# A change to a kernel

A Trainium2 kernel in raw Bass. Each change is traced through the code before it is run; then its result is given, and at the end why.

## The inputs

From the reference program:

~~~python
kernel_name = 'mk_early_fusion_d1_tok_img1024_r4_d589b7'
~~~

The reference program's inputs, by name, type and shape:

~~~text
x: float32 [32, 96, 96, 3]
txt: float32 [32, 128, 256]
L0_tok_W: float32 [256, 768]
L0_tok_b: float32 [256]
L0_attn_W_Q: float32 [256, 256]
L0_attn_W_K: float32 [256, 256]
L0_attn_W_V: float32 [256, 256]
L0_ffn_g_info: float32 [12, 2, 256]
L0_ffn_W_qkv: float32 [256, 768]
L0_ffn_W_proj: float32 [256, 256]
L0_ffn_b_proj: float32 [256]
~~~

## The kernel

This version passes the check below. Parts that the changes do not touch are left out, as marked.

~~~python
from contextlib import ExitStack
import concourse.bass as bass
from concourse import mybir
F32 = mybir.dt.float32
F16 = mybir.dt.float16
ALU = mybir.AluOpType
ACT = mybir.ActivationFunctionType
AX_X = mybir.AxisListType.X
B, D = 32, 256
NTOK, NTXT = 36, 128
T = NTOK + NTXT
PATCH = 768
H, DH, REG = 16, 16, 5
P = 128
TAIL = T - P
GAP = 64
PT = GAP + TAIL
NPAIR = B // 2
TQ = T + REG
QTAIL = TQ - P
KC = D // P
NE = B * NTOK // P
KE = PATCH // P
# ... lines 24 to 27 left out
KPAD = 192
# ... lines 29 to 32 left out
def need(eng, sem, count):
    if not isinstance(count, int) or count > 0:
        eng.wait_ge(sem, count)
def upto(count, most):
    return min(count, most) if isinstance(count, int) else count
def run_steps(eng, stages, first, loop_from, loop_to, last, unroll):
    def one(step, t, u):
        for lag, total, emit in stages:
            if t is None:
                n = step - lag
                if 0 <= n < total:
                    emit(n, n % unroll, n // unroll)
            else:
                emit(t * unroll + (u - lag), (u - lag) % unroll, t + (u - lag) // unroll)
    for step in range(first, loop_from):
        one(step, None, 0)
    with eng.Fori(loop_from // unroll, loop_to // unroll) as t:
        for u in range(unroll):
            one(None, t, u)
    for step in range(loop_to, last):
        one(step, None, 0)
def fusion_program(nc, xt, txt, w_tok, b_tok, a_wqt, a_wkt, a_wv, f_wqkv, f_wqt, f_g, f_wp, f_bp, consts, consts16, out):
# ... lines 55 to 61 left out
    with ExitStack() as whole:
# ... lines 63 to 69 left out
        wv2 = sb("wv2", [P, KC, D])
        wp = sb("wp", [P, KC, D])
        bp = sb("bp", [P, D])
        ident = con[:, C_ID:C_ID + P]
# ... lines 74 to 77 left out
def first_phase(nc, keep, scratch, xt, txt, w_tok, b_tok, a_wqt, a_wkt, a_wv, f_wqkv, f_wqt, f_g, f_wp, f_bp, consts):
    con, ident16, ident, h0, ht, x2t, wv2, wp, bp = keep
    with ExitStack() as ctx:
# ... lines 81 to 141 left out
        with nc.Block() as block:
            @block.sync
            def _(sp):
# ... lines 145 to 149 left out
                for dst, src in ((wqt, a_wqt), (wkt, a_wkt), (wv, a_wv)):
                    sp.dma_start(dst[:, :, :], src).then_inc(ld_w1, 16)
                sp.dma_start(wqk2[:, :, :], f_wqkv[:, :, 0:2 * D]).then_inc(ld_w2, 16)
                sp.dma_start(wv2[:, :, :], f_wqkv[:, :, 2 * D:3 * D]).then_inc(ld_w2, 16)
                sp.dma_start(wqt2[:, :, :], f_wqt).then_inc(ld_w2, 16)
                sp.dma_start(gcol[:, :], f_g).then_inc(ld_w2, 16)
                sp.dma_start(wp[:, :, :], f_wp).then_inc(ld_w2, 16)
# ... lines 157 to 176 left out
                def store_q(n, k, half):
                    sp.wait_ge(s["q_dup"], 2 * n + 2)
                    for i, src in enumerate((qh, ql)):
                        for c in range(KC):
                            dst = scratch["q"][c * 8:c * 8 + 8, i, :, :, :].rearrange("h d b t -> h d (b t)")
                            sp.dma_start(dst[:, :, bass.ds(n * 2 * TQ, 2 * TQ)],
                                         src[k][:, c, :, :].rearrange("p b t -> p (b t)")).then_inc(st_q[k], 16)
                def store_k(n, k, half):
                    sp.wait_ge(s["k_lo"], n + 1)
                    for i, src in enumerate((kh, kl)):
                        for c in range(KC):
                            dst = scratch["k"][c * 8:c * 8 + 8, i, :, :, :].rearrange("h d b t -> h d (b t)")
                            sp.dma_start(dst[:, :, bass.ds(n * 2 * T, 2 * T)], src[k][:, c, :]).then_inc(st_k[k], 16)
                def store_sim(n, k, half):
                    sp.wait_ge(s["sim_evac"], n + 1)
                    sp.sem_inc(s["sp_turn"], 1)
                    for i in range(2):
                        sp.dma_start(scratch["sim"][i, :, bass.ds(n * 2 * T, 2 * T)],
                                     ss[k][32 * (1 - i):32 * (1 - i) + H, :]).then_inc(st_s[k], 16)
                run_steps(sp, [(-1, NPAIR, load_h), (4, NPAIR, store_q), (4, NPAIR, store_k), (4, NPAIR, store_sim)],
                          -1, 6, 14, NS, 2)
                for j in range(2):
                    sp.wait_ge(st_q[j], 64 * NPAIR // 2)
                    sp.wait_ge(st_k[j], 64 * NPAIR // 2)
                    sp.wait_ge(st_s[j], 32 * NPAIR // 2)
            @block.gpsimd
            def _(pool):
# ... lines 204 to 211 left out
                def rstd(mv, ve, rs, i):
                    def emit(n, k, half):
                        pool.wait_ge(s[f"mv{i}_done"], (n + 1) * 3)
                        pool.sem_inc(s["pool_turn"], 1)
                        pool.tensor_scalar(ve[:, :], mv[:, :, 1], EPS, 1.0, ALU.add, ALU.mult).then_inc(s[f"ve{i}_done"], 1)
                        pool.wait_ge(s[f"ve{i}_done"], n + 1)
                        pool.tensor_tensor(rs[:, :], ve[:, :], mhalf[:, :], ALU.pow).then_inc(s[f"rs{i}_done"], 1)
                        pool.wait_ge(s[f"rs{i}_done"], n + 1)
                    return emit
                def register_copies(n, k, half):
                    pool.wait_ge(s["q_lo"], n + 1)
                    pool.sem_inc(s["pool_turn"], 1)
                    for i, t in enumerate((qh[k], ql[k])):
                        t3 = t[:, :, :, :].rearrange("p c b t -> p (c b) t")
                        pool.tensor_copy(t3[:, :, T:TQ], t3[:, :, 0:REG]).then_inc(s["q_dup"], 1)
                        pool.wait_ge(s["q_dup"], 2 * n + i + 1)
                        pool.sem_inc(s["pool_turn"], 1)
# ... lines 229 to 231 left out
            def _(pe):
                pe.wait_ge(ld_w0, 48)
                for n in range(NE):
# ... lines 235 to 237 left out
                    for c in range(KE):
                        mm = pe.matmul(pP[:, n % 2, 0:D], xi[n % 3][:, c, :], wt[:, c, :], start=(c == 0), stop=(c == KE - 1))
                    mm.then_inc(s["e_done"], 1)
                pe.wait_ge(ld_w1, 48)
                for i in range(KC):
                    for c in range(KC):
                        mm = pe.matmul(pV[:, 0, i * D:(i + 1) * D], wqt[:, c, i * P:(i + 1) * P], wkt[:, c, :],
                                       start=(c == 0), stop=(c == KC - 1))
                mm.then_inc(s["wqk_done"], 1)
# ... lines 247 to 249 left out
                for i in range(KC):
                    for c in range(KC):
                        mm = pe.matmul(pS[:, i * H:(i + 1) * H], wqt2[:, c, i * P:(i + 1) * P], gblk[:, c, :],
                                       start=(c == 0), stop=(c == KC - 1))
                mm.then_inc(s["wg_done"], 1)
# ... lines 255 to 257 left out
                def transpose_in(x, done):
                    for c in range(KC):
                        for j in range(3):
                            w = PT if j == 2 else P
                            mm = pe.transpose(pT[:, c, j * P:j * P + w], x[0:w, j, c * P:(c + 1) * P], ident[0:w, 0:w])
                    mm.then_inc(s[done], 1)
                def t1(n, k, half):
                    pe.wait_ge(s["x1_ready"], 3 * n + 3)
                    need(pe, s["x2t_ready"], (n - 2) * 2)
                    transpose_in(x1, "t1_done")
                def t2(n, k, half):
                    pe.wait_ge(s["x2_ready"], 3 * n + 3)
# ... lines 270 to 276 stand in the diff
                            mm = pe.matmul(pP[:, m, 0:2 * T], wqk[:, c, m * P:(m + 1) * P],
                                           x1t[k][:, c, :, :].rearrange("p b t -> p (b t)"), start=(c == 0), stop=(c == KC - 1))
                    mm.then_inc(s["qt_done"], 1)
                def rows_by(lhs, rhs, done):
                    for b in range(2):
                        for c in range(KC):
                            pe.matmul(pV[:, 0, b * D:(b + 1) * D], lhs(b, c, 0, P), rhs(c), start=(c == 0), stop=(c == KC - 1))
                    for b in range(2):
                        w = GAP if b == 0 else TAIL
                        for c in range(KC):
# ... lines 287 to 292 stand in the diff
                def scores(n, k, half):
                    pe.wait_ge(s["qt_ready"], n + 1)
                    need(pe, s["sm_done"], 3 * n)
                    flat = x1t[k][:, :, :, :].rearrange("p c b t -> p c (b t)")
                    for b in range(2):
# ... lines 298 to 300 left out
                    for b in range(2):
                        w = GAP if b == 0 else TAIL
                        for c in range(KC):
                            mm = pe.matmul(pS[GAP * b:GAP * b + w, 2 * P:2 * P + T], qt[:, c, b * T + P:b * T + P + w],
                                           flat[:, c, b * T:b * T + T], start=(c == 0), stop=(c == KC - 1))
                    mm.then_inc(s["s_done"], 1)
                def ptrans(n, k, half):
                    pe.wait_ge(s["p_ready"], 5 * n + 5)
                    need(pe, s["sim_evac"], n - 1)
                    for b in range(2):
                        pe.transpose(pR[:, b * P:(b + 1) * P], p0[:, b, :], ident)
                    pe.transpose(pR[:, 2 * P:2 * P + PT], p2[0:PT, 0:P], ident[0:PT, 0:PT])
                    pe.transpose(pR[0:PT, 2 * P + PT:2 * P + 2 * PT], p2[0:PT, P:P + PT], ident[0:PT, 0:PT]).then_inc(s["pt_done"], 1)
                def context(n, k, half):
                    pe.wait_ge(s["pts_ready"], (n + 1) * 2)
                    need(pe, s["v_ready"], upto((n + 2) * 2, 2 * NPAIR))
                    for b in range(2):
                        pe.matmul(pV[:, 0, b * D:(b + 1) * D], pts[:, b * P:(b + 1) * P], v0[k][:, b, :], start=True, stop=True)
                    for b in range(2):
                        w = GAP if b == 0 else TAIL
                        pe.matmul(pV[GAP * b:GAP * b + w, 1, 0:D], pts[:, 2 * P + GAP * b:2 * P + GAP * b + w], v0[k][:, b, :],
                                  start=True, stop=False, skip_group_check=True)
                    pe.matmul(pV[0:PT, 1, 0:D], ptt[0:PT, :], vt[k][0:PT, :], start=False, stop=True,
                              skip_group_check=True).then_inc(s["pv_done"], 1)
                def qk_columns(n, col, done):
                    for m in range(KC):
                        for c in range(KC):
                            mm = pe.matmul(pP[:, m, 0:2 * T], wqk2[:, c, col + m * P:col + (m + 1) * P],
                                           x2t[:, c, bass.ds(n * 2 * T, 2 * T)], start=(c == 0), stop=(c == KC - 1))
                    mm.then_inc(s[done], 1)
                def qcols(n, k, half):
                    pe.wait_ge(s["x2t_ready"], (n + 1) * 2)
                    need(pe, s["qt_ready"], upto(n + 3, NPAIR))
                    qk_columns(n, 0, "q_done")
                def kcols(n, k, half):
                    pe.wait_ge(s["q_lo"], n + 1)
                    qk_columns(n, D, "k_done")
                def simparts(n, k, half):
                    pe.wait_ge(s["q_hi"], 2 * n + 2)
                    need(pe, s["pts_ready"], upto((n + 2) * 2, 2 * NPAIR))
                    for c in range(KC):
                        pe.matmul(pR[32:64, 0:2 * T], con[:, C_OB + 32 * c:C_OB + 32 * c + 32], qsq[:, c, :],
                                  start=(c == 0), stop=(c == KC - 1), skip_group_check=True)
# ... lines 344 to 351 stand in the diff
                act.wait_ge(s["wqk_done"], 1)
                nc.scalar.activation(wqk[:, :, :].rearrange("p c d -> p (c d)"), pV[:, 0, :], ACT.Copy, scale=1.0 / 16.0).then_inc(s["wqk_ready"], 1)
                def exps(n, k, half):
                    act.wait_ge(s["nm_ready"], n + 1)
                    need(act, s["pt_done"], n)
# ... lines 357 to 359 left out
                    nc.scalar.activation(p2[0:PT, 0:P], sm[0:PT, 2 * P:3 * P], ACT.Exp, bias=nm[0:PT, 2:3],
                                         accum_out=su[0:PT, 2:3]).then_inc(s["p_ready"], 1)
                    for b in range(2):
                        r = slice(GAP * b, GAP * b + (GAP if b == 0 else TAIL))
                        nc.scalar.activation(p2[r, P + GAP * b:P + GAP * b + TAIL], sm[r, 3 * P:2 * P + T], ACT.Exp, bias=nm[r, 2:3],
                                             accum_out=su[r, 3:4]).then_inc(s["p_ready"], 1)
                def qt_copy(n, k, half):
                    act.wait_ge(s["qt_done"], n + 1)
                    need(act, s["s_done"], n)
                    nc.scalar.activation(qt[:, :, :], pP[:, :, 0:2 * T], ACT.Copy).then_inc(s["qt_ready"], 1)
                def v_copy(n, k, half):
                    act.wait_ge(s["v_done"], n + 1)
                    nc.scalar.activation(v0[k][:, :, :].rearrange("p b d -> p (b d)"), pV[:, 0, :], ACT.Copy).then_inc(s["v_ready"], 1)
                    nc.scalar.activation(vt[k][0:PT, :], pV[0:PT, 1, 0:D], ACT.Copy).then_inc(s["v_ready"], 1)
                def x1t_copy(n, k, half):
                    act.wait_ge(s["t1_done"], n + 1)
                    need(act, s["s_done"], n - 1)
                    nc.scalar.activation(x1t[k][:, :, :, 0:P], pT[:, :, 0:2 * P].rearrange("p c (b t) -> p c b t", b=2),
                                         ACT.Copy).then_inc(s["x1t_ready"], 1)
                    nc.scalar.activation(x1t[k][:, :, :, P:T],
                                         pT[:, :, 2 * P:3 * P].rearrange("p c (b t) -> p c b t", b=2)[:, :, :, 0:TAIL],
                                         ACT.Copy).then_inc(s["x1t_ready"], 1)
                def q_high(n, k, half):
                    act.wait_ge(s["q_done"], n + 1)
                    need(act, st_q[k], half * 64)
                    need(act, s["sim_done"], n)
                    q4 = pP[:, :, 0:2 * T].rearrange("p c (b t) -> p c b t", b=2)
                    nc.scalar.activation(qsq[:, :, :], pP[:, :, 0:2 * T], ACT.Square).then_inc(s["q_hi"], 1)
                    nc.scalar.activation(qh[k][:, :, :, 0:T], q4, ACT.Copy, scale=0.25).then_inc(s["q_hi"], 1)
                def k_high(n, k, half):
                    act.wait_ge(s["k_done"], n + 1)
                    need(act, st_k[k], half * 64)
                    nc.scalar.activation(kh[k][:, :, :], pP[:, :, 0:2 * T], ACT.Copy).then_inc(s["k_hi"], 1)
                def sim_copy(n, k, half):
# ... lines 394 to 400 stand in the diff
                dve.wait_ge(ld_w0, 48)
                dve.tensor_copy(ident16[:, :], ident).then_inc(s["id16_ready"], 1)
                for n in range(NE):
                    dve.wait_ge(s["e_done"], n + 1)
                    if n >= 3:
                        dve.wait_ge(st_he[n % 3], 16 * (n // 3))
                    dve.tensor_tensor(he[n % 3][:, :], pP[:, n % 2, 0:D], bt[:, :], ALU.add).then_inc(s["e_evac"], 1)
# ... lines 408 to 414 left out
                for c in range(KC):
                    dve.tensor_scalar(gblk[:, c, :], con[:, C_OB + 32 * c:C_OB + 32 * c + H], gn[:, c:c + 1], None,
# ... lines 417 to 419 left out
                dve.tensor_copy(wg[:, :, 0:H], pS[:, 0:KC * H].rearrange("p (c h) -> p c h", c=KC)).then_inc(s["wg_ready"], 1)
                def rows(n, j):
                    return h0[:, bass.ds(n * 2 + j, 1), :].rearrange("p a d -> p (a d)") if j < 2 else \
                        ht[0:PT, bass.ds(n, 1), :].rearrange("p a d -> p (a d)")
                def width(j):
                    return PT if j == 2 else P
                def stats(n, st, mv, i):
                    dve.sem_inc(s["dve_turn"], 1)
# ... lines 428 to 430 left out
                    dve.sem_inc(s["dve_turn"], 1)
# ... lines 432 to 438 left out
                def stats1(n, k, half):
                    dve.wait_ge(ld_h[k], half * 96 + 96)
                    stats(n, st1, mv1, 1)
                def norm1(n, k, half):
# ... lines 443 to 445 left out
                def masks(n, k, half):
                    dve.wait_ge(s["s_done"], n + 1)
                    need(dve, s["p_ready"], 5 * n)
                    dve.sem_inc(s["dve_turn"], 1)
                    for j, (c0, w, c) in enumerate(((0, P, C_M0), (P, P, C_M0), (2 * P, T, C_MT))):
                        r = width(j)
                        dve.tensor_tensor_reduce(sm[0:r, c0:c0 + w], pS[0:r, c0:c0 + w], con[0:r, c:c + w], 1.0, -3e38,
                                                 ALU.add, ALU.max, mx[0:r, j:j + 1]).then_inc(s["sm_done"], 1)
                    dve.wait_ge(s["sm_done"], 3 * n + 3)
                    dve.tensor_scalar(nm[:, :], mx[:, :], -1.0, None, ALU.mult).then_inc(s["nm_ready"], 1)
                def sums(n, k, half):
                    dve.wait_ge(s["p_ready"], 5 * n + 5)
                    dve.tensor_tensor(su[0:PT, 2:3], su[0:PT, 2:3], su[0:PT, 3:4], ALU.add).then_inc(s["sum_added"], 1)
                    dve.wait_ge(s["sum_added"], n + 1)
                    dve.reciprocal(rsum[:, :], su[:, 0:3]).then_inc(s["rsum_ready"], 1)
                def pts_copy(n, k, half):
                    dve.wait_ge(s["pt_done"], n + 1)
                    need(dve, s["pv_done"], n)
                    dve.tensor_copy(pts[:, :], pR[:, 0:2 * P + PT]).then_inc(s["pts_ready"], 1)
                    dve.tensor_copy(ptt[0:PT, :], pR[0:PT, 2 * P + PT:2 * P + 2 * PT]).then_inc(s["pts_ready"], 1)
                def h1_stats2(n, k, half):
                    dve.wait_ge(s["pv_done"], n + 1)
                    dve.wait_ge(s["rsum_ready"], n + 1)
                    for j in range(3):
                        r = width(j)
                        src = pV[:, 0, j * D:(j + 1) * D] if j < 2 else pV[0:PT, 1, 0:D]
                        dve.scalar_tensor_tensor(out=rows(n, j), in0=src, scalar=rsum[0:r, j:j + 1], in1=rows(n, j),
                                                 op0=ALU.mult, op1=ALU.add).then_inc(s["h1_done"], 1)
                    dve.wait_ge(s["h1_done"], 3 * n + 3)
                    stats(n, st2, mv2, 2)
                def norm2(n, k, half):
                    dve.wait_ge(s["rs2_done"], n + 1)
                    need(dve, s["t2_done"], n)
                    normalise(n, x2, mv2, rs2, "x2_ready")
                def x2t_copy(n, k, half):
# ... lines 481 to 483 left out
                    dve.tensor_copy(pair[:, :, :, P:T],
                                    pT[:, :, 2 * P:3 * P].rearrange("p c (b t) -> p c b t", b=2)[:, :, :, 0:TAIL]).then_inc(s["x2t_ready"], 1)
                def q_low(n, k, half):
                    dve.wait_ge(s["q_hi"], 2 * n + 2)
                    q4 = pP[:, :, 0:2 * T].rearrange("p c (b t) -> p c b t", b=2)
                    dve.scalar_tensor_tensor(out=ql[k][:, :, :, 0:T], in0=q4, scalar=0.25, in1=qh[k][:, :, :, 0:T],
                                             op0=ALU.mult, op1=ALU.subtract).then_inc(s["q_lo"], 1)
# ... lines 491 to 498 stand in the diff
    with ExitStack() as ctx:
        def sb(name, shape, dt=F32):
            return ctx.enter_context(nc.sbuf_tensor(name, shape, dt))
        def sem(name):
            return ctx.enter_context(nc.semaphore(name))
        sq = sb("sq", [P, H, QUARTER])
        num = sb("num", [P, H, QUARTER])
        nrm = sb("nrm", [P, H * QUARTER])
        rec = sb("rec", [P, H * QUARTER])
        cos = sb("cos", [P, H, QUARTER])
# ... lines 509 to 521 left out
        ps = ctx.enter_context(nc.psum_tensor("ps_class", [P, 512], F32))
# ... lines 523 to 525 left out
        with nc.Block() as block:
            @block.sync
            def _(sp):
                for i, dst in enumerate((sq, num)):
                    sp.dma_start(dst[:, :, :], scratch["sim"][i, :, :].rearrange("h (p t) -> p h t", t=QUARTER)).then_inc(ld, 16)
# ... lines 531 to 538 left out
            def _(pe):
                pe.wait_ge(dve_step, 8)
                pe.transpose(ps[0:2, 0:P], ext[:, :], ident).then_inc(ext_t, 1)
# ... lines 542 to 544 left out
            def _(dve):
# ... lines 546 to 572 left out
                dve.scalar_tensor_tensor(out=cn[:, :], in0=ca[:, :], scalar=-1.0, in1=nreg, op0=ALU.mult, op1=ALU.add).then_inc(dve_step, 1)
# ... lines 574 to 580 left out
def second_phase(nc, keep, scratch, consts16, out):
    con, ident16, ident, h0, ht, x2t, wv2, wp, bp = keep
    with ExitStack() as ctx:
# ... lines 584 to 589 left out
        QW = H * TQ + 32
        qs = [sb(f"qs{j}", [P, QW], F16) for j in range(4)]
        ks = [sb(f"ks{j}", [P, H, KPAD], F16) for j in range(4)]
# ... lines 593 to 596 left out
        em = sb("em", [P, H, TQ])
        et = sb("et", [P, H // 2, TQ])
        xc = [sb(f"xc{j}", [P, KC, 2 * T]) for j in range(2)]
        vm = [sb(f"vm{j}", [P, H, 32]) for j in range(4)]
        vt = [sb(f"vt2_{j}", [P, H, 32]) for j in range(4)]
        os_ = sb("os", [P, 4, TQ])
        rd = sb("rd", [P, 2, H])
        on = sb("on", [P, 2, D])
        OFW = KC * TQ + 24
        of = [sb(f"of{j}", [P, OFW]) for j in range(2)]
        hb = sb("hb", [P, 3, D])
        ot = [sb(f"ot{j}", [P, 3, D]) for j in range(2)]
        pA = [ps(f"pA{j}", [P, 512]) for j in range(2)]
        pB = [ps(f"pB{j}", [P, 512]) for j in range(2)]
        pO = ps("pO", [P, 2, 512])
# ... lines 612 to 618 stand in the diff
        ld_shift = [sem(f"ld_shift{j}") for j in range(4)]
        ld_xc = [sem(f"ld_xc{j}") for j in range(2)]
        st_out = [sem(f"st_out{j}") for j in range(2)]
        def q_head(j, rows, h, c0, w):
            return qs[j][0:rows, h * TQ + c0:h * TQ + c0 + w]
# ... lines 624 to 628 left out
        def tiles(group):
# ... lines 630 to 632 left out
            return [(4 * g + 2 * i + j, GAP * j, i) for i in range(2) for j in range(2)]
        def pair_of(n, half, k):
            return half * 2 + k // 2
        with nc.Block() as block:
            @block.gpsimd
            def _(pool):
                blank = []
                for j in range(4):
                    blank += [(qs[j][64:P, :], 0.0), (qs[j][0:64, H * TQ:QW], 0.0), (ks[j][:, :, :], 0.0),
                              (vm[j][:, :, 16:32], 1.0), (vt[j][:, :, :], 0.0)]
                blank += [(of[j][:, KC * TQ:OFW], 0.0) for j in range(2)]
                for j in range(4):
                    v4 = vt[j][:, :, :].rearrange("p (g e) c -> p g e c", e=2)
                    blank += [(v4[GAP * e:GAP * e + TAIL, :, e, 16:17], 1.0) for e in range(2)]
# ... lines 647 to 649 left out
                def biased(n, k, half):
# ... lines 651 to 654 left out
                    pool.tensor_tensor(hb[:, 0:2, :], h0[:, bass.ds(p * 2, 2), :], bp[:, :].rearrange("p (a d) -> p a d", a=1).broadcast_to([P, 2, D]),
                                       ALU.add).then_inc(s["hb_ready"], 1)
                    pool.wait_ge(s["hb_ready"], 2 * p + 1)
                    pool.tensor_tensor(hb[0:PT, 2, :], ht[0:PT, bass.ds(p, 1), :].rearrange("p a d -> p (a d)"), bp[0:PT, :],
                                       ALU.add).then_inc(s["hb_ready"], 1)
                run_steps(pool, [(3, B, biased)], 2, *LOOP, NSTEP, 4)
            @block.sync
            def _(sp):
                sp.wait_ge(s["set_up"], SETUP + 8)
                for j in range(4):
                    q3 = qs[j][:, 0:H * TQ].rearrange("p (h t) -> p h t", h=H)
                    sp.dma_start(q3[65:66, :, T:TQ], consts16[0:1, 0:H * REG].rearrange("o (h t) -> o h t", h=H)).then_inc(ld_set, 16)
                    sp.dma_start(ks[j][SHIFT_ROW:P, :, 0:T], consts16[1:2, 0:H * T].rearrange("o (h t) -> o h t", h=H)).then_inc(ld_set, 16)
                def load_stack(n, k, half):
# ... lines 669 to 678 left out
                    for i, dst in enumerate((q3[64:66, :, 0:T], ks[k][64:66, :, 0:T])):
                        row = scratch["cls"][2 * i:2 * i + 2, bass.ds(n * T, T)].rearrange("r (a t) -> r a t", a=1)
                        sp.dma_start(dst, row.broadcast_to([2, H, T])).then_inc(ld_stack[k], 16)
                def load_xc(n, k, half):
# ... lines 683 to 686 left out
                    sp.dma_start(xc[k // 2][:, :, :], x2t[:, :, bass.ds(p * 2 * T, 2 * T)]).then_inc(ld_xc[k // 2], 16)
                def load_shift(n, k, half):
                    sp.wait_ge(s["mt_evac"], 2 * n + 2)
# ... lines 690 to 692 left out
                    for e in range(2):
                        sp.dma_start(q4[SHIFT_ROW:P, :, e, P:TQ], mrt[k % 2][:, GAP * e:GAP * e + QTAIL]).then_inc(ld_shift[k], 16)
                def store_out(n, k, half):
# ... lines 696 to 698 left out
                    pp = k // 2
                    sp.wait_ge(s["out_ready"], 3 * p + 3)
                    sp.dma_start(out[bass.ds(p * 2, 2), 0:P, :].rearrange("b t d -> t b d"), ot[pp][:, 0:2, :]).then_inc(st_out[pp], 16)
                    for b in range(2):
                        sp.dma_start(out[bass.ds(p * 2 + b, 1), P:T, :].rearrange("b t d -> t (b d)"),
                                     ot[pp][GAP * b:GAP * b + TAIL, 2, :]).then_inc(st_out[pp], 16)
                run_steps(sp, [(-1, B, load_stack), (0, B, load_xc), (1, B, load_shift), (3, B, store_out)], -1, 4, 28, NSTEP, 4)
                for j in range(2):
                    sp.wait_ge(st_out[j], 48 * NPAIR // 2)
            @block.tensor
            def _(pe):
                pe.wait_ge(ld_set, 128)
                pe.wait_ge(s["set_up"], SETUP + 8)
                def logits(pD, group, n, k, rows, shifted):
                    for h, at, slot in tiles(group):
                        if shifted:
                            lhs = ks[k][:, h, P:KPAD] if group[0] else ks[k][:, h, 0:P]
                            rhs = q_head(k, P, h, 0, TQ)
                        else:
                            lhs = q_head(k, rows, h, P, GAP) if group[0] else q_head(k, rows, h, 0, P)
                            rhs = ks[k][0:rows, h, 0:T]
                        w = TQ if shifted else T
                        m = GAP if group[0] else P
                        mm = pe.matmul(pD[at:at + m, slot * w:(slot + 1) * w], lhs, rhs, start=True, stop=True)
                    return mm
                def a_group(i):
                    def emit(n, k, half):
                        if i == 0:
                            pe.wait_ge(ld_stack[k], half * 112 + 112)
                        need(pe, s["a_max"], NG * n + i - 1)
                        logits(pA[i % 2], GROUPS[i], n, k, SHIFT_ROW, False).then_inc(s["a_done"], 1)
                    return emit
                def b_group(i):
                    def emit(n, k, half):
                        if i == 0:
                            pe.wait_ge(ld_shift[k], half * 48 + 48)
                        need(pe, s["e_ready"], NG * n + i - 1)
                        logits(pB[i % 2], GROUPS[i], n, k, P, True).then_inc(s["b_done"], 1)
                    return emit
# ... lines 738 to 746 stand in the diff
                            dst = pO[32 * q:32 * q + 32, a // 2, (a % 2) * TQ:(a % 2 + 1) * TQ]
                            pe.matmul(dst, vm[k][:, h, :], em[:, h, :], start=True, stop=False, skip_group_check=True)
                        for q in range(4):
                            h = 4 * a + q
                            dst = pO[32 * q:32 * q + 32, a // 2, (a % 2) * TQ:(a % 2 + 1) * TQ]
                            mm = pe.matmul(dst, vt[k][:, h, :], et[:, h // 2, :], start=False, stop=True, skip_group_check=True)
                        mm.then_inc(s["pv_done"], 1)
                    return emit
# ... lines 755 to 774 stand in the diff
                def c2(n, k, half):
                    pe.wait_ge(s["on_ready"], 2 * n + 2)
                    for c in range(KC):
# ... lines 778 to 807 stand in the diff
            def _(act):
                act.wait_ge(s["set_up"], SETUP + 8)
                def mt_copy(n, k, half):
                    act.wait_ge(s["mt_done"], n + 1)
                    if not isinstance(n, int) or n >= 2:
# ... lines 813 to 839 stand in the diff
                        act.wait_ge(s["b_done"], NG * n + i + 1)
                        need(act, s["pv_done"], 4 * (n - 1) + i // 3 + 1)
# ... lines 842 to 848 stand in the diff
                dve.wait_ge(s["set_up"], SETUP + 8)
                def a_max(i):
                    tail, g = GROUPS[i]
                    def emit(n, k, half):
                        dve.wait_ge(s["a_done"], NG * n + i + 1)
                        c0 = 16 + 2 * g if tail else 2 * g
                        dve.tensor_reduce(mx[k % 2][:, c0:c0 + 2], pA[i % 2][:, 0:2 * T].rearrange("p (a t) -> p a t", t=T),
                                          AX_X, ALU.max).then_inc(s["a_max"], 1)
                    return emit
                def negate(n, k, half):
# ... lines 859 to 893 stand in the diff
    r = np.arange(P)
    c[:, C_ID:C_ID + P] = np.eye(P)
    c[:, C_M0:C_M0 + P] = np.where(r[None, :] <= r[:, None], 0.0, MASKED)
    query = np.where(r < TAIL, P + r, np.where(r >= GAP, P + r - GAP, T))
    c[:, C_MT:C_MT + T] = np.where(np.arange(T)[None, :] <= query[:, None], 0.0, MASKED)
    c[:, C_BB:C_BB + P] = r[:, None] // DH == r[None, :] // DH
    for k in range(KC):
        c[:, C_OB + 32 * k:C_OB + 32 * k + H] = (k * P + r[:, None]) // DH == np.arange(H)[None, :]
# ... lines 902 to 906 left out
    c[:, C_HALF + 1] = np.where((r >= TAIL) & (r < QTAIL), 0.5, 1.0)
    c16 = np.zeros((2, H * T), np.float16)
    c16[0, 0:H * REG] = CLASS
# ... lines 910 to 944 left out
~~~

## The check

Each version is built for the chip and then run in the instruction-level simulator with its race detector on. The run must end, and the outputs must be finite and agree with the reference within bounds. A version can fail by a data race, a semaphore race, a deadlock, NaN or inf, wrong values, a read of memory that it has not written, or a refusal by the build. The simulator fills memory that was never written with NaN and refuses most reads of bytes that still belong to an earlier tile. The race detector takes semaphore waits and drains, with what follows from them, as order. Queue order serves between TensorE's matmuls and transposes, except in the row-tile case below; on another engine it does not order a compute instruction's write after an earlier compute instruction's read, whatever the distance. It also counts as data races, when nothing orders them, two engines on one PSUM bank and 32-partition quadrant, reads included; two matmuls from different row tiles of one tiling mode into one bank and quadrant; and two Pool instructions in which different Q7 cores both read or both write the same 16 partitions, the cores being counted from each operand's start partition. A wait on an engine's compute instruction covers its earlier compute instructions. Most reads of SBUF or PSUM bytes last written under another tensor's name are refused, padding included.

## Change 1, to the kernel above

~~~diff
--- before.py
+++ after.py
@@ -270,7 +270,6 @@
                     need(pe, s["x1t_ready"], upto((n + 3) * 2, 2 * NPAIR))
                     transpose_in(x2, "t2_done")
                 def qproj(n, k, half):
-                    pe.wait_ge(s["x1t_ready"], (n + 1) * 2)
                     need(pe, s["k_lo"], n - 2)
                     for m in range(KC):
                         for c in range(KC):
@@ -287,6 +286,7 @@
                             mm = pe.matmul(pV[GAP * b:GAP * b + w, 1, 0:D], lhs(b, c, P, w), rhs(c), start=(c == 0), stop=(c == KC - 1))
                     mm.then_inc(s[done], 1)
                 def vproj(n, k, half):
+                    pe.wait_ge(s["x1t_ready"], (n + 1) * 2)
                     need(pe, s["h1_done"], (n - 1) * 3)
                     flat = x1t[k][:, :, :, :].rearrange("p c b t -> p c (b t)")
                     rows_by(lambda b, c, t, w: flat[:, c, b * T + t:b * T + t + w], lambda c: wv[:, c, :], "v_done")
@@ -344,8 +344,8 @@
                         mm = pe.matmul(pR[0:32, 0:2 * T], wg[:, c, :], x2t[:, c, bass.ds(n * 2 * T, 2 * T)],
                                        start=(c == 0), stop=(c == KC - 1), skip_group_check=True)
                     mm.then_inc(s["sim_done"], 1)
-                run_steps(pe, [(2, NPAIR, qproj), (4, NPAIR, t2), (2, NPAIR, vproj), (1, NPAIR, t1), (4, NPAIR, qcols),
-                               (3, NPAIR, ptrans), (3, NPAIR, context), (4, NPAIR, kcols), (2, NPAIR, scores),
+                run_steps(pe, [(2, NPAIR, vproj), (4, NPAIR, t2), (2, NPAIR, qproj), (1, NPAIR, t1), (3, NPAIR, ptrans),
+                               (4, NPAIR, qcols), (2, NPAIR, scores), (3, NPAIR, context), (4, NPAIR, kcols),
                                (4, NPAIR, simparts)], 0, *LOOP, NS, 2)
             @block.scalar
             def _(act):
@@ -394,7 +394,7 @@
                     act.wait_ge(s["sim_done"], n + 1)
                     need(act, st_s[k], half * 32)
                     nc.scalar.activation(ss[k][:, :], pR[0:64, 0:2 * T], ACT.Copy).then_inc(s["sim_evac"], 1)
-                run_steps(act, [(3, NPAIR, exps), (2, NPAIR, qt_copy), (2, NPAIR, v_copy), (1, NPAIR, x1t_copy), (4, NPAIR, q_high),
+                run_steps(act, [(3, NPAIR, exps), (2, NPAIR, v_copy), (2, NPAIR, qt_copy), (1, NPAIR, x1t_copy), (4, NPAIR, q_high),
                                 (4, NPAIR, k_high), (4, NPAIR, sim_copy)], 0, *LOOP, NS, 2)
             @block.vector
             def _(dve):
@@ -491,8 +491,8 @@
                 def k_low(n, k, half):
                     dve.wait_ge(s["k_hi"], n + 1)
                     dve.tensor_tensor(kl[k][:, :, :], pP[:, :, 0:2 * T], kh[k][:, :, :], ALU.subtract).then_inc(s["k_lo"], 1)
-                run_steps(dve, [(3, NPAIR, masks), (4, NPAIR, x2t_copy), (1, NPAIR, norm1), (3, NPAIR, sums), (3, NPAIR, pts_copy),
-                                (4, NPAIR, q_low), (3, NPAIR, h1_stats2), (0, NPAIR, stats1), (4, NPAIR, k_low), (3, NPAIR, norm2)],
+                run_steps(dve, [(3, NPAIR, masks), (1, NPAIR, norm1), (4, NPAIR, x2t_copy), (3, NPAIR, sums), (3, NPAIR, pts_copy),
+                                (4, NPAIR, q_low), (0, NPAIR, stats1), (3, NPAIR, h1_stats2), (4, NPAIR, k_low), (3, NPAIR, norm2)],
                           0, 6, 16, NS, 2)
 def class_phase(nc, keep, scratch):
     con, ident16, ident = keep[:3]
@@ -612,7 +612,7 @@
         pX = ps("pX", [P, 2, 512])
         pM16 = pX[:, 1, :].bitcast(F16)
         names = ("set_up a_done a_max mh_ready mt_done mt_evac b_done e_ready pv_done os_ready c1_done rd_ready on_ready "
-                 "c2_done of_copied of_ready v_done v_ready f_done hb_ready out_ready").split()
+                 "c2_done of_copied of_ready v_done v_ready f_done hb_ready out_ready pe_turn").split()
         s = {n: sem(n) for n in names}
         ld_set = sem("ld_set")
         ld_stack = [sem(f"ld_stack{j}") for j in range(4)]
@@ -738,9 +738,9 @@
                 def pv_group(a):
                     def emit(n, k, half):
                         if a == 0:
-                            p = pair_of(n, half, k)
-                            pe.wait_ge(s["v_ready"], 6 * p + 6)
-                            need(pe, s["os_ready"], n)
+                            pe.wait_ge(s["v_ready"], 6 * pair_of(n, half, k) + 6)
+                        if a % 2 == 0:
+                            need(pe, s["os_ready"], 2 * n - 1 + a // 2)
                         pe.wait_ge(s["e_ready"], NG * n + 3 * a + 3)
                         for q in range(4):
                             h = 4 * a + q
@@ -755,20 +755,24 @@
                 def max_rows(n, k, half):
                     pe.wait_ge(s["mh_ready"], n + 1)
                     if k % 2 == 0:
-                        need(pe, s["out_ready"], 3 * (pair_of(n, half, k) - 1))
+                        need(pe, s["out_ready"], 3 * (pair_of(n, half, k) - 2) + 1)
                     else:
-                        need(pe, s["v_ready"], 6 * (pair_of(n, half, k) + 1))
+                        pe.wait_ge(s["v_ready"], 6 * pair_of(n, half, k) + 4)
                     pe.transpose(pM16[0:16, 0:P], mh[k % 2][:, 0:16], ident16[:, :])
                     pe.transpose(pM16[0:8, P:2 * P], mh[k % 2][:, 16:24], ident16[:, :]).then_inc(s["mt_done"], 1)
-                def c1(n, k, half):
-                    pe.wait_ge(s["os_ready"], n + 1)
-                    need(pe, s["mt_evac"], upto(2 * n + 6, 2 * B))
-                    if isinstance(n, int) and n == B - 2:
-                        pe.wait_ge(s["out_ready"], 3 * (NPAIR - 1))
-                    if isinstance(n, int) and n == B - 1:
-                        pe.wait_ge(s["of_copied"], n)
+                def c1_first(n, k, half):
+                    pe.wait_ge(s["os_ready"], 2 * n + 2)
+                    if k % 2 == 0:
+                        need(pe, s["out_ready"], 3 * pair_of(n, half, k))
+                    else:
+                        pe.wait_ge(s["v_ready"], upto(6 * (pair_of(n, half, k) + 2), 6 * NPAIR))
+                    need(pe, s["of_copied"], n)
                     for a in range(4):
-                        pe.transpose(pX[:, 0, a * P:(a + 1) * P], os_[:, a, 0:P], ident)
+                        mm = pe.transpose(pX[:, 0, a * P:(a + 1) * P], os_[:, a, 0:P], ident)
+                    mm.then_inc(s["c1_done"], 1)
+                def c1_tail(n, k, half):
+                    pe.wait_ge(s["mt_evac"], upto(2 * n + 6, 2 * B))
+                    pe.sem_inc(s["pe_turn"], 1)
                     for a in range(4):
                         mm = pe.transpose(pX[0:QTAIL, 1, a * P:(a + 1) * P], os_[:, a, P:TQ], ident)
                     mm.then_inc(s["c1_done"], 1)
@@ -778,30 +782,37 @@
                         pe.transpose(pX[:, 0, c * TQ:c * TQ + P], on[:, 0, c * P:(c + 1) * P], ident)
                         mm = pe.transpose(pX[:, 0, c * TQ + P:(c + 1) * TQ], on[0:QTAIL, 1, c * P:(c + 1) * P], ident[0:QTAIL, 0:QTAIL])
                     mm.then_inc(s["c2_done"], 1)
-                def rows_of(lhs, w_, done):
-                    for b in range(2):
+                def rows_of(part, lhs, w_, done):
+                    for b in range(2) if part == 0 else (part - 1,):
+                        w, t, at = (GAP if b == 0 else TAIL, P, GAP * b) if part == 0 else (P, 0, 0)
+                        dst = pX[at:at + w, 1, 0:D] if part == 0 else pX[:, 0, b * D:(b + 1) * D]
                         for c in range(KC):
-                            pe.matmul(pX[:, 0, b * D:(b + 1) * D], lhs(b, c, 0, P), w_[:, c, :], start=(c == 0), stop=(c == KC - 1))
-                    for b in range(2):
-                        w = GAP if b == 0 else TAIL
-                        for c in range(KC):
-                            mm = pe.matmul(pX[GAP * b:GAP * b + w, 1, 0:D], lhs(b, c, P, w), w_[:, c, :], start=(c == 0), stop=(c == KC - 1))
+                            mm = pe.matmul(dst, lhs(b, c, t, w), w_[:, c, :], start=(c == 0), stop=(c == KC - 1))
                     mm.then_inc(s[done], 1)
-                def vproj(n, k, half):
-                    if k % 2 == 1:
-                        return
-                    p, pp = pair_of(n, half, k), k // 2
-                    pe.wait_ge(ld_xc[pp], half * 16 + 16)
-                    pe.wait_ge(s["mt_evac"], 2 * n + 2)
-                    need(pe, s["of_copied"], n - 1)
-                    rows_of(lambda b, c, t, w: xc[pp][:, c, b * T + t:b * T + t + w], wv2, "v_done")
-                def project(n, k, half):
-                    if k % 2 == 0:
-                        return
-                    pe.wait_ge(s["of_ready"], n + 1)
-                    rows_of(lambda b, c, t, w: of[b][:, c * TQ + t:c * TQ + t + w], wp, "f_done")
-                between = {1: [(3, B, pv_group(3)), (1, B, max_rows)], 3: [(3, B, c1)], 4: [(2, B, pv_group(0))], 6: [(3, B, c2)],
-                           7: [(2, B, pv_group(1))], 9: [(1, B, vproj), (3, B, project)], 10: [(2, B, pv_group(2))]}
+                def vproj(part):
+                    def emit(n, k, half):
+                        if k % 2 == 1:
+                            return
+                        pp = k // 2
+                        if part == 0:
+                            pe.wait_ge(ld_xc[pp], half * 16 + 16)
+                            pe.wait_ge(s["mt_evac"], 2 * n + 2)
+                        if part == 1:
+                            need(pe, s["of_copied"], n - 1)
+                        rows_of(part, lambda b, c, t, w: xc[pp][:, c, b * T + t:b * T + t + w], wv2, "v_done")
+                    return emit
+                def project(part):
+                    def emit(n, k, half):
+                        if k % 2 == 0:
+                            return
+                        if part == 0:
+                            pe.wait_ge(s["of_ready"], n + 1)
+                        rows_of(part, lambda b, c, t, w: of[b][:, c * TQ + t:c * TQ + t + w], wp, "f_done")
+                    return emit
+                between = {0: [(3, B, pv_group(3))], 1: [(1, B, max_rows)], 2: [(3, B, c1_first)], 3: [(3, B, c1_tail)],
+                           4: [(2, B, pv_group(0))], 6: [(2, B, pv_group(1))], 7: [(3, B, c2)],
+                           9: [(1, B, vproj(0)), (3, B, project(0)), (2, B, pv_group(2))], 10: [(1, B, vproj(1)), (3, B, project(1))],
+                           11: [(1, B, vproj(2)), (3, B, project(2))]}
                 run_steps(pe, [stage for i in range(NG) for stage in [(2, B, b_group(i)), (0, B, a_group(i))] + between.get(i, [])],
                           0, *LOOP, NSTEP, 4)
             @block.scalar
@@ -813,27 +824,33 @@
                         act.wait_ge(ld_shift[(k - 2) % 4], 48 * (half + 1 if k >= 2 else half))
                     nc.scalar.activation(mr[k % 2][:, :], pM16[0:16, 0:P], ACT.Copy).then_inc(s["mt_evac"], 1)
                     nc.scalar.activation(mrt[k % 2][:, :], pM16[0:8, P:2 * P], ACT.Copy).then_inc(s["mt_evac"], 1)
-                def os_copy(n, k, half):
-                    act.wait_ge(s["pv_done"], 4 * n + 4)
-                    need(act, s["c1_done"], n)
-                    nc.scalar.activation(os_[:, :, :].rearrange("p (i a) t -> p i (a t)", i=2), pO[:, :, 0:2 * TQ], ACT.Copy).then_inc(s["os_ready"], 1)
+                def os_copy(i):
+                    def emit(n, k, half):
+                        act.wait_ge(s["pv_done"], 4 * n + 2 * i + 2)
+                        need(act, s["c1_done"], 2 * n)
+                        nc.scalar.activation(os_[:, 2 * i:2 * i + 2, :].rearrange("p a t -> p (a t)"), pO[:, i, 0:2 * TQ],
+                                             ACT.Copy).then_inc(s["os_ready"], 1)
+                    return emit
                 def of_copy(n, k, half):
                     act.wait_ge(s["c2_done"], n + 1)
                     nc.scalar.activation(of[k % 2][:, 0:KC * TQ], pX[:, 0, 0:KC * TQ], ACT.Copy).then_inc(s["of_copied"], 1)
-                def v_copy(n, k, half):
+                def v_tails(n, k, half):
                     if k % 2 == 1:
                         return
-                    p = pair_of(n, half, k)
-                    act.wait_ge(s["v_done"], p + 1)
+                    act.wait_ge(s["v_done"], 3 * pair_of(n, half, k) + 1)
                     need(act, s["pv_done"], 4 * (n - 2))
-                    for b in range(2):
-                        nc.scalar.activation(vm[k + b][:, :, 0:16], pX[:, 0, b * D:(b + 1) * D].rearrange("p (h d) -> p h d", h=H),
-                                             ACT.Copy).then_inc(s["v_ready"], 1)
                     for b in range(2):
                         src = pX[GAP * b:GAP * b + TAIL, 1, 0:D].rearrange("p (g e d) -> p g e d", e=2, d=DH)
                         dst = vt[k + b][:, :, 0:16].rearrange("p (g e) d -> p g e d", e=2)
                         for e in range(2):
                             nc.scalar.activation(dst[GAP * e:GAP * e + TAIL, :, e, :], src[:, :, e, :], ACT.Copy).then_inc(s["v_ready"], 1)
+                def v_first(n, k, half):
+                    if k % 2 == 1:
+                        return
+                    act.wait_ge(s["v_done"], 3 * pair_of(n, half, k) + 3)
+                    for b in range(2):
+                        nc.scalar.activation(vm[k + b][:, :, 0:16], pX[:, 0, b * D:(b + 1) * D].rearrange("p (h d) -> p h d", h=H),
+                                             ACT.Copy).then_inc(s["v_ready"], 1)
                 def e_group(i):
                     tail, g = GROUPS[i]
                     def emit(n, k, half):
@@ -842,7 +859,8 @@
                         dst = (et if tail else em)[:, 2 * g:2 * g + 2, :].rearrange("p a t -> p (a t)")
                         nc.scalar.activation(dst, pB[i % 2][:, 0:2 * TQ], ACT.Exp).then_inc(s["e_ready"], 1)
                     return emit
-                between = {0: [(1, B, mt_copy)], 1: [(3, B, os_copy)], 6: [(3, B, of_copy)], 9: [(1, B, v_copy)]}
+                between = {0: [(3, B, os_copy(1))], 1: [(1, B, mt_copy)], 7: [(3, B, of_copy), (2, B, os_copy(0))], 9: [(1, B, v_tails)],
+                           11: [(1, B, v_first)]}
                 run_steps(act, [stage for i in range(NG) for stage in [(2, B, e_group(i))] + between.get(i, [])], 0, *LOOP, NSTEP, 4)
             @block.vector
             def _(dve):
@@ -859,35 +877,44 @@
                     dve.wait_ge(s["a_max"], NG * n + NG)
                     need(dve, s["mt_done"], n - 1)
                     dve.tensor_scalar(mh[k % 2][:, :], mx[k % 2][:, :], -1.0, -CLASS, ALU.mult, ALU.max).then_inc(s["mh_ready"], 1)
-                def norm(n, k, half):
-                    dve.wait_ge(s["c1_done"], n + 1)
-                    need(dve, s["c2_done"], n)
-                    for i, r in ((0, P), (1, QTAIL)):
+                def denominators(i):
+                    def emit(n, k, half):
+                        r = QTAIL if i else P
+                        dve.wait_ge(s["c1_done"], 2 * n + 1 + i)
                         t4 = pX[0:r, i, :].rearrange("p (h e) -> p h e", e=32)
                         dve.reciprocal(rd[0:r, i, :].rearrange("p (h a) -> p h a", a=1), t4[:, :, 16:17]).then_inc(s["rd_ready"], 1)
-                    dve.wait_ge(s["rd_ready"], 2 * n + 2)
-                    for i, r in ((0, P), (1, QTAIL)):
+                    return emit
+                def norm(i):
+                    def emit(n, k, half):
+                        r = QTAIL if i else P
+                        dve.wait_ge(s["rd_ready"], 2 * n + 1 + i)
+                        need(dve, s["c2_done"], n)
                         t4 = pX[0:r, i, :].rearrange("p (h e) -> p h e", e=32)
                         dve.scalar_tensor_tensor(out=on[0:r, i, :].rearrange("p (h d) -> p h d", h=H), in0=t4[:, :, 0:16],
                                                  scalar=con[0:r, C_HALF + i:C_HALF + i + 1],
                                                  in1=rd[0:r, i, :].rearrange("p (h a) -> p h a", a=1).broadcast_to([r, H, DH]),
                                                  op0=ALU.mult, op1=ALU.mult).then_inc(s["on_ready"], 1)
+                    return emit
                 def registers(n, k, half):
                     dve.wait_ge(s["of_copied"], n + 1)
                     o3 = of[k % 2][:, 0:KC * TQ].rearrange("p (c t) -> p c t", c=KC)
                     dve.tensor_tensor(o3[:, :, 0:REG], o3[:, :, 0:REG], o3[:, :, T:TQ], ALU.add).then_inc(s["of_ready"], 1)
-                def residual(n, k, half):
-                    if k % 2 == 0:
-                        return
-                    p, pp = pair_of(n, half, k), k // 2
-                    dve.wait_ge(s["f_done"], p + 1)
-                    dve.wait_ge(s["hb_ready"], 2 * p + 2)
-                    need(dve, st_out[pp], 48 * half)
-                    for j in range(3):
-                        r = PT if j == 2 else P
-                        src = pX[:, 0, j * D:(j + 1) * D] if j < 2 else pX[0:PT, 1, 0:D]
-                        dve.tensor_tensor(ot[pp][0:r, j, :], src, hb[0:r, j, :], ALU.add).then_inc(s["out_ready"], 1)
-                between = {3: [(3, B, norm)], 7: [(3, B, registers)], 10: [(3, B, residual)], 11: [(0, B, negate)]}
+                def residual(tails):
+                    def emit(n, k, half):
+                        if k % 2 == 0:
+                            return
+                        p, pp = pair_of(n, half, k), k // 2
+                        dve.wait_ge(s["f_done"], 3 * p + (1 if tails else 3))
+                        dve.wait_ge(s["hb_ready"], 2 * p + 2)
+                        need(dve, st_out[pp], 48 * half)
+                        if tails:
+                            dve.tensor_tensor(ot[pp][0:PT, 2, :], pX[0:PT, 1, 0:D], hb[0:PT, 2, :], ALU.add).then_inc(s["out_ready"], 1)
+                        else:
+                            for j in range(2):
+                                dve.tensor_tensor(ot[pp][:, j, :], pX[:, 0, j * D:(j + 1) * D], hb[:, j, :], ALU.add).then_inc(s["out_ready"], 1)
+                    return emit
+                between = {3: [(3, B, denominators(0))], 4: [(3, B, norm(0)), (3, B, denominators(1))], 5: [(3, B, norm(1))],
+                           8: [(3, B, registers)], 10: [(3, B, residual(True))], 11: [(0, B, negate), (3, B, residual(False))]}
                 run_steps(dve, [stage for i in range(NG) for stage in [(0, B, a_max(i))] + between.get(i, [])], 0, *LOOP, NSTEP, 4)
 def _constants(np):
     c = np.zeros((P, C_END), np.float32)
~~~

### Trace

1. Hunks, in order.
- First-phase PE: the wait on `x1t_ready` moves from `qproj` to `vproj`, and the stage list is reordered (vproj, t2, qproj, t1, ptrans, qcols, scores, context, kcols, simparts). Touches pV, pT, pP, pR, pS.
- First-phase ACT: `v_copy` goes before `qt_copy`.
- First-phase DVE: `norm1` goes before `x2t_copy`, `stats1` before `h1_stats2`.
- Second phase: new semaphore `pe_turn`.
- `pv_group` waits on `os_ready` per pO bank. `max_rows` has new counts. `c1` splits in two, and `vproj`/`project` split into parts 0, 1, 2 (`v_done`, `f_done` now 3 per pair).
- ACT: `os_copy(i)`, `v_tails`, `v_first`. DVE: `denominators`, `norm`, `residual` split. `between` tables are new.

2. First-phase wait move. At step S, `vproj` and `qproj` both have n = S-2, and vproj is first on the PE queue with `pe.wait_ge(s["x1t_ready"], (n + 1) * 2)`. qproj is therefore still behind it. Is pV free at n=0, when ACT has read it for `wqk`? The x1t copy follows the wqk activation on ACT, and a wait covers earlier ones. Later, `h1_done >= (n-1)*3` means tiles up to S-4 are evacuated, and the last context before step S was tile S-4. Closed.

3. Other first-phase banks. Context (S-3) waits `v_ready` up to tile S-2, so it overwrites pV after both copies. qcols waits `qt_ready` S-1, so pP is free; qproj waits `k_lo` S-4. ptrans waits `sim_evac` S-4, and simparts waits `pts_ready` through S-3. t1 waits x2t of tile S-4, whose t2 is earlier in this step. x1t slot: `s_done >= n-1` covers tile n-2. The v0 slot is covered through h1_done by pv_done of n-2.

4. Can the first phase deadlock? PE t1 needs norm1(S-1) and x2t_copy(S-4). DVE does masks(S-3) (s_done from step S-1), norm1 (rs1 from step S-1), then x2t_copy (t2 issued second). ACT exps(S-3) needs that masks; v_copy needs vproj, issued first; qt_copy needs qproj. ptrans needs exps, qcols needs qt_copy, scores needs masks, context needs pts_copy and v_copy. Each supplier is earlier, so no cycle arises.

5. DVE write after read: does `stats1(S)`, moved up, overwrite mv1 while norm1(S-1) still reads? From S=3 `dve.wait_ge(s["sum_added"], n + 1)` in sums lies between them and covers norm1. At S=1 and 2 neither sums nor h1_stats2 runs, so the sequence norm1, stats1 is what it was before; the interior of `normalise` and `stats` is left out. The Pool reads of mv1 are closed by norm1's wait on rs1.

6. Second phase, per-step order. `e_ready, NG * n + 3 * a + 3` with four groups gives NG=12. On PE: pv3(S-3) after i=0, max_rows(S-1) at 1, c1_first(S-3) at 2, c1_tail at 3, pv0(S-2) at 4, pv1 at 6, c2(S-3) at 7, vproj/project from 9 to 11. vproj needs n=S-1 even (S odd) and project needs n=S-3 odd (S even), so they alternate.

7. pO and os_. pv0(n) and pv1 write bank 0 after `os_ready >= 2n-1`, which is os_copy(0) of n-1. pv2 asks 2n, which is os_copy(1) of n-1. ACT emits os_copy(0)(S-2) at i=7 and os_copy(1)(S-3) at i=0, so the counts run 2n+1, 2n+2. os_copy(0)(n) waits pv_done 4n+2 and c1_done 2n, which is both halves of tile n-1 read from os_. It reads bank 0 while pv2 writes bank 1: different banks.

8. pX bank 1, max_rows.
- S odd, n even: step S-1 ran project for tile n-3, pair p-2; `3*(p-2)+1` is that pair's tail residual, emitted before the other two (i=10 before 11). At n=4: count 1.
- S even, n odd: step S-1 ran vproj of pair p; `6*p+4` is the four v_tails increments, emitted before v_first's two.
- n=2 (S=3): count -2 is skipped, and mt_copy(1) could still be reading bank 1. b_group(0) for tile 1, earlier in PE's step 3, waits ld_shift[1]; load_shift(1) waits `mt_evac` 4. Ordered.

9. c1_tail waits mt_evac min(2n+6,64)=2S, so mt_copy(S-1) has read. vproj(0)/project(0) follow c2, which waits `on_ready` 2n+2, so denominators and norm have left bank 1. In the last trips, c1_first(30) waits out_ready 45, all of pair 14, and this covers bank 1 as well; c1_first(31) waits of_copied 31, which follows norm(30).

10. pX bank 0. c1_first n even waits out_ready 3p, pairs to p-1, and project was for n-1. n odd: `6*(p+2)` covers vproj of n+1, pair p+1; n=29 gives 96, exactly the total. At n=0, os_ready 2 comes from ACT after v_first(0). c2 waits norm; vproj(1) waits of_copied n-1, tiles to S-3; project follows `of_ready`. v_first waits v_done 3p+3, hence no ACT read while part 2 writes. Residual heads wait 3p+3.

11. Second-phase cycles. DVE denominators(0) stands after a_max(3), whose a_group(3) follows c1_first on PE; c1_first needs only step S-1 DVE work and os_copy(1), which stands after e_group(0). c1_tail needs mt_copy, after e_group(1). c2 at 7 needs norm(1), after a_max(5). of_copy stands after e_group(7), registers after a_max(8), project(0) at 9. b_group(i) needs e_group(i-2), and no blocking ACT stage comes before one needed sooner. No cycle.

12. SBUF reuse. rd[:, i] is rewritten after c1_done(n), which follows of_copied n, c2(n-1) and norm(n-1). `on` is held by c2_done n. `of` is held by c2_done, which follows project on PE. vt and vm: v_tails waits pv_done 4(n-2), covering tile n-3; v_first follows it on ACT.

13. Count changes against unseen waits: `load_xc` hides its wait. Could a `v_done` count there now be too weak? load_shift(n-2), just before on SP, waits mt_evac of max_rows(n-2) at PE step n-1. vproj of tile n-4 was PE step n-3, so xc is free whichever count is used. Pool's `biased` wait is left out; out_ready still counts 3 per pair.

14. Legality. `for b in range(2) if part == 0 else (part - 1,)` gives b=0 for part 1 and 1 for part 2. Outputs stay inside one bank: 2*256 columns, 4*128 columns, 2*169 copied. The PSUM rule that one matmul output stays inside one bank, from the Trainium skill, holds. The two bank-0 groups run one after the other, so the second `start` clears only finished groups' bits. `pe_turn` is never waited on.

15. Weighing: no fault was found. The riskiest access is max_rows writing pX bank 1 while only part of the pair's evacuation is awaited; `6 * pair_of(n, half, k) + 4` and `3 * (pair_of(n, half, k) - 2) + 1` close it, because tails are emitted first. The rest of the risk sits in left-out lines. The forecast is a pass.

Verdict before the run: it passes the check (chance of passing: 90 in 100).

### Result

The version passed the check.

## Why change 1 passed

A near version failed with a data race:

~~~text
RaceCondition: Single-core race (core 0)
WRITE(x1t0) without proper synchronization with prior op READ(x1t0) which is PE instruction #70, but this WRITE is only synchronized with PE instructions through #69.
Prior Instruction I-865 :  PE Matmult out=[dt.float32@pV_set:[[1024, 128], [1, 256]]] in=[dt.float32@wv_set:[[512, 128], [1, 256]], dt.float32@x1t0_set:[[656, 128], [1, 128]]] start_tensor_calc=True stop_tensor_calc=False tile_size=(128, 128) tile_position=(0, 0) 
[cut]
~~~

From that version to this one (the hunks that bear on the fault; 5 others are left out):

~~~diff
--- before.py
+++ after.py
@@ -271,5 +271,4 @@
                     transpose_in(x2, "t2_done")
                 def qproj(n, k, half):
-                    pe.wait_ge(s["x1t_ready"], (n + 1) * 2)
                     need(pe, s["k_lo"], n - 2)
                     for m in range(KC):
@@ -288,4 +287,5 @@
                     mm.then_inc(s[done], 1)
                 def vproj(n, k, half):
+                    pe.wait_ge(s["x1t_ready"], (n + 1) * 2)
                     need(pe, s["h1_done"], (n - 1) * 3)
                     flat = x1t[k][:, :, :, :].rearrange("p c b t -> p c (b t)")
~~~

The easiest place to break is tile 0 of the first phase. `vproj` now stands first in the PE stage list, and both it and `qproj` read `x1t[k]`. Only ACT's `x1t_copy` writes that buffer.

`vproj`'s other wait, `need(pe, s["h1_done"], (n - 1) * 3)`, has count -3 at n=0 and is not emitted. The line that keeps the version right is `pe.wait_ge(s["x1t_ready"], (n + 1) * 2)`, now in `vproj`. `qproj` follows on the same queue, so it stays covered too.

The near version kept this wait in `qproj`, behind `vproj`. Its message names a matmul into `pV_set` from `wv_set` and `x1t0_set`, which is `vproj`'s first loop. The conflicting WRITE of `x1t0` is likely `x1t_copy` of tile 0. That copy waits on `t1_done`, which covers PE only through the transposes issued before `vproj`, and this fits "only synchronized with PE instructions through #69" with the read at #70.

The deciding rule comes from the check and the code: a read and a write on two engines need a semaphore wait between them, and stage order in Python gives none across queues.

On a chip. No chip run of this version is shown, and a pass in the simulator leaves that open.

The trace in hindsight. The forecast was right. Step 2 decided it, by checking that the moved wait sits in the stage that now goes first.

Step 11 is false where it says "c1_first needs only step S-1 DVE work and os_copy(1)". `c1_first` also waits on `of_copied` n and, for odd k, on `v_ready`. Both are ACT increments from step S-1, so there is still no cycle.

Step 15 named `max_rows` as the riskiest access; the near run put the break at `vproj`, which step 2 had closed. Step 5 rested partly on left-out lines (`normalise`, `stats`) and on the earlier sequence at S=1 and 2, and step 13 on the left-out wait in `biased`; its argument for `load_xc` holds without the hidden wait. The pass settles these doubts for the check.

To carry over. When stages on one engine's queue are reordered, check that a wait once inherited from an earlier stage now stands in whichever stage comes first, and test tile 0, where `need` drops counts of zero or less.
